# A change to a kernel

A Trainium2 kernel in raw Bass for eight cores. Each change is traced through the code before it is run; then its result is given, and at the end why.

## The inputs

From the reference program:

~~~python
kernel_name = 'mk_rec_standalone_d1_rec_r8_442ca6'
~~~

The reference program's inputs, by name, type and shape, before any split over the cores:

~~~text
r_input_ids: int32 [2048, 64]
L0_rec_item_emb: float32 [25001, 64]
L0_rec_pos_emb: float32 [64, 64]
L0_rec_ln1_g: float32 [2, 64]
L0_rec_ln1_b: float32 [2, 64]
L0_rec_Wq: float32 [2, 64, 64]
L0_rec_bq: float32 [2, 64]
L0_rec_Wk: float32 [2, 64, 64]
L0_rec_bk: float32 [2, 64]
L0_rec_Wv: float32 [2, 64, 64]
L0_rec_bv: float32 [2, 64]
L0_rec_ln2_g: float32 [2, 64]
L0_rec_ln2_b: float32 [2, 64]
L0_rec_W1: float32 [2, 64, 64]
L0_rec_b1: float32 [2, 64]
L0_rec_W2: float32 [2, 64, 64]
L0_rec_b2: float32 [2, 64]
L0_rec_lnf_g: float32 [64]
L0_rec_lnf_b: float32 [64]
L0_rec_out_item_emb: float32 [25000, 64]
~~~

## The kernel

This version passes the check below. Parts that the changes do not touch are left out, as marked.

~~~python
from contextlib import ExitStack
import concourse.bass as bass
from concourse import mybir
F32 = mybir.dt.float32
BF16 = mybir.dt.bfloat16
I32 = mybir.dt.int32
ALU = mybir.AluOpType
ACT = mybir.ActivationFunctionType
AX = mybir.AxisListType.X
P = 128
CORES = 8
LANES = 4
WIDE = 2
TILES = 8
PAIRS = TILES // 2
EPS = 1e-3
SEED = float(0x5F3759DF + 0xCB0000)
MASKED = -(2.0 ** 100)
class Steps:
    def __init__(self, sem, names):
        self.sem = sem
        self.per_pass = len(names)
        self.index = {name: i + 1 for i, name in enumerate(names)}
        assert len(self.index) == len(names)
    def at(self, n, *name):
        return n * self.per_pass + self.index[name]
    def start(self, n):
        return n * self.per_pass
def each(*names):
    return [(name, v) for name in names for v in range(WIDE)]
CHAIN = ("sum", "diff", "m2", "spread", "var64", "seed", "half", "times", "newton", "e1", "e2", "poly", "rstd")
def norm_steps(k):
    return [(name + k,) for name in CHAIN]
def recommender(nc, ids, item_emb, pos_emb, wqT, wkT, wv, w1, w2, cols, rows, out_emb, const, out):
    B, S = ids.shape
    NI, D = item_emb.shape
    NO = out_emb.shape[0]
    MASK_ID = NI - 1
    assert S == 64 and D == 64 and B % P == 0
    BATCH = 16 * LANES
    PASSES = B // BATCH
    T = B * S // P
    GROUPS = B // P
    TQ = T // P if T >= P else 1
    TR = min(T, P)
    HALF = NO // 2
    NSL = 500
    SLICES = NO // NSL
    STORES = GROUPS * SLICES // 2
    SBUFS = 7
    PG = P // BATCH
    SEQS = LANES * PASSES
    PER = 2
    LAG = 4
    RAWS = 4
    EL = 4
    PIECE = 4 * EL
    CHUNK = P * PIECE
    RAW_LOADS = -(-NO // CHUNK)
    ROUNDS = [(k, e) for k in range(RAW_LOADS) for e in range(2) if e == 0 or (k + 1) * CHUNK <= NO]
    assert HALF % NSL == 0 and (NO % CHUNK) % (2 * EL) == 0 and (NO % CHUNK) // (2 * EL) <= P
    ctx = ExitStack()
    with ctx:
        def sem(name):
            return ctx.enter_context(nc.semaphore(name))
        hid = ctx.enter_context(nc.sbuf_tensor("s_hid", [P, B], F32))
        embT = ctx.enter_context(nc.sbuf_tensor("s_embT", [P, HALF], F32))
        outs_all = ctx.enter_context(nc.sbuf_tensor("s_outs", [P, SBUFS * 2 * NSL], F32))
# ... lines 69 to 71 left out
        def sb(name, shape, dt=F32):
            return ph1.enter_context(nc.sbuf_tensor("s_" + name, shape, dt))
# ... lines 74 to 82 left out
        bd = {k: sb("bd_" + k, [P, P]) for k in ("m", "w1", "w2", "w1b", "w2b")}
# ... lines 84 to 88 left out
        LT = sb("LT", [P, LANES, 32])
        col = sb("col", [P, cols.shape[1]])
        row = sb("row", [P, 3, D])
# ... lines 92 to 100 left out
        LN = range(LANES)
        GR = range(LANES // WIDE)
        work = sb("work", [P, 14, 512])
        def slot(i):
            return work[:, i, :]
        def tiles(i):
            return work[:, i, :].rearrange("p (t f) -> p t f", f=D)
        tokens = sb("tokens", [P, SEQS, TILES, D])
        def SEQ(n, u):
            return tokens[:, n * LANES + u]
        G = [slot(v) for v in range(WIDE)]
        XN = [tiles(i) for i in (2, 3, 10, 11)]
        KT = [slot(i) for i in (4, 5, 8, 9)]
        QT = [slot(i) for i in (6, 7, 12, 13)]
        BLK = [sb(f"BLK{v}", [P, TILES, P]) for v in range(WIDE)]
        VG = sb("VG", [P, LANES, PAIRS, P])
        RES = [VG[:, u].rearrange("p x f -> p (x f)") for u in LN]
# ... lines 118 to 120 left out
        def S2N(u, n):
            spare = u < WIDE and n % 2
            return (S2Nb[:, u, :] if spare else S2[:, LANES + u, :]).rearrange("p (t f) -> p t f", f=D)
# ... lines 124 to 132 left out
        GP = PG * D
# ... lines 134 to 145 left out
        XLM = sb("XLM", [P, D])
# ... lines 147 to 163 left out
        X2 = ph1.enter_context(nc.sbuf_tensor("s_X2", [P, PASSES, D], F32))
        pl = [ph1.enter_context(nc.psum_tensor(f"pl{u}", [P, 512], F32)) for u in LN]
        pr = ph1.enter_context(nc.psum_tensor("pr", [P, 512], F32))
        pm = ph1.enter_context(nc.psum_tensor("pm", [P, 512], F32))
        po = [ph1.enter_context(nc.psum_tensor(f"po{i}", [P, 512], F32)) for i in range(2)]
        AT_Q, AT_XL, AT_T, AT_G = P, P + WIDE * TILES, 2 * P, 3 * P
# ... lines 170 to 193 left out
        act_g = [sem(f"act_g{g}") for g in GR]
        pe_g = [sem(f"pe_g{g}") for g in GR]
# ... lines 196 to 205 left out
        DZ = [Steps(dve_z[g], norm_steps("") + [("kflag",)]) for g in GR]
        DL = [Steps(dve_g[g], dve_steps) for g in GR]
        AL = [Steps(act_g[g], act_steps) for g in GR]
        PL = [Steps(pe_g[g], pe_steps) for g in GR]
        DR = Steps(dve_row, [("now",), ("kept",), ("xlm",), ("abn",)] + norm_steps("_a")
# ... lines 211 to 213 left out
        AR = Steps(act_row, [("qT",), ("exp",), ("a2T",)])
        PR = Steps(pe_row, [("xl",), ("qT",), ("g2",), ("s2",), ("flag",), ("p2T",), ("a2",), ("a2T",), ("o2",)])
# ... lines 216 to 220 left out
        DE = Steps(dve_end, end_steps)
        AE = Steps(act_end, [("yT",), ("hT",), ("fin",)])
        PE = Steps(pe_end, [("yT",), ("h",), ("o",), ("z",), ("fin",)])
# ... lines 224 to 227 left out
        LAST = PASSES - 1
        EARLY = 2 * 19
# ... lines 230 to 237 left out
        def bc(ap, w=D):
            return ap.unsqueeze(2).broadcast_to([ap.shape[0], ap.shape[1], w])
        zeros = [bd["m"], bd["w1"], bd["w2"], bdv, bdg, bd["w1b"], bd["w2b"], last_i, G2B, bv3, BLK[0], BLK[1], P2T,
                 kflag[0], kflag[1], LT, X2]
        CLEARED = len(zeros) + 1
        CLEARED_ALL = CLEARED + 2 * LANES
        LOADS = 20 + 2 * LANES
        CW = [("ident", ident), ("maskid", maskid), ("later", later), ("ksel", ksel), ("rsel", rsel), ("other", other),
              ("abrow", abrow), ("ab01", ab01)]
        SET_ACT = 5
        SET_IDX, SET_KEPT = 8, 9
        SET_DVE = SET_KEPT + 2 + 3 + 7 + 3 + 2
        FILL_FIRST = 4
        def setup_sp(sp):
            sp.dma_start(ids_in[0:TR], ids_tiles[:, 0], allow_slow_non_contiguous=True).then_inc(ids_loaded, 16)
            sp.dma_start(fill_row[:], item_emb[NI - 1:NI].broadcast_to([P, D])).then_inc(fill_in, 16)
            sp.dma_start(pos[0:S, :], pos_emb).then_inc(pos_in[0], 16)
# ... lines 255 to 265 left out
            for dst, src in plain[:2]:
                sp.dma_start(dst, src, allow_slow_non_contiguous=True).then_inc(loaded, 16)
            for dst, src in plain[2:]:
                sp.dma_start(dst, src, allow_slow_non_contiguous=True).then_inc(loaded, 16)
            sp.wait_ge(cleared, CLEARED)
            for dst, src in into:
                sp.dma_start(dst, src, allow_slow_non_contiguous=True).then_inc(loaded, 16)
            sp.wait_ge(idrow_clear, 1)
            for n in range(PASSES):
# ... lines 275 to 277 left out
        def emb_parts(load):
            left_over = NO - load * CHUNK
            return (P, PIECE) if left_over >= CHUNK else (left_over // (2 * EL), 2 * EL)
        def load_raw(act, load):
            n, items = emb_parts(load)
            if load >= RAWS:
                act.wait_ge(turned, ROUNDS.index((load - RAWS, 1)) + 1)
            act.dma_start(raw[load % RAWS][0:n, 0:items, :].rearrange("p a f -> p (a f)"),
                          out_emb[load * CHUNK:load * CHUNK + n * items].rearrange("(p a) f -> p (a f)", a=items)).then_inc(raw_in[load % RAWS], 16)
        def table_pe(pe, rounds):
            for r in rounds:
                load, e = ROUNDS[r]
                n, items = emb_parts(load)
                pe.wait_ge(raw_in[load % RAWS], 16 * (load // RAWS + 1))
                if r >= len(po):
                    pe.wait_ge(emb_put, r - len(po) + 1)
                for a in range(EL):
                    at = 2 * EL * e + 2 * a
                    m = nc.tensor.transpose(po[r % 2][:, a * P:a * P + n],
                                            raw[load % RAWS][0:n, at:at + 2, :].rearrange("p a f -> p (a f)"), ident[0:n, 0:n])
                m.then_inc(turned, 1)
        def table_act(act, rounds):
            for r in rounds:
                load, e = ROUNDS[r]
                n, items = emb_parts(load)
                at = load * CHUNK // 2
                act.wait_ge(turned, r + 1)
                nc.scalar.activation(embT[:, at:at + n * items // 2].rearrange("q (p a) -> q p a", a=items // 2)[:, :, EL * e:EL * e + EL],
                                     po[r % 2][:, :].rearrange("q (a p) -> q p a", a=EL)[:, 0:n, :], ACT.Copy).then_inc(emb_put, 1)
                if e == 1 and load + RAWS < RAW_LOADS:
                    load_raw(act, load + RAWS)
        def setup_act(act):
            act.dma_start(ident[:], const[:, 0:P]).then_inc(ident_in, 16)
            act.dma_start(cstage[:, 0:const.shape[1]], const[:, :]).then_inc(const_in, 16)
            act.wait_ge(set_pe, 2 + 4)
            nc.scalar.activation(bd["m"][0:D, 0:D], pr[0:D, 0:D], ACT.Copy, scale=0.125).then_inc(set_act, 1)
            nc.scalar.activation(bd["m"][D:P, D:P], pr[D:P, 0:D], ACT.Copy, scale=0.125).then_inc(set_act, 1)
            nc.scalar.activation(m2dup[:, 0:D], pr[0:D, 64:128], ACT.Copy, scale=0.125).then_inc(set_act, 1)
            nc.scalar.activation(m2dup[:, D:P], pr[0:D, 64:128], ACT.Copy, scale=0.125).then_inc(set_act, 1)
            nc.scalar.activation(cbias[:, :], pr[:, 128:130], ACT.Copy, scale=0.125).then_inc(set_act, 1)
        def setup_pool(pool):
            for t in zeros:
                nc.gpsimd.memset(t[:], 0).then_inc(cleared, 1)
            nc.gpsimd.memset(ones_b[:], 1.0).then_inc(cleared, 1)
            pool.wait_ge(cleared, CLEARED)
            for ab in range(2):
                for u in LN:
                    nc.gpsimd.memset(G2B[ab * D:ab * D + D, u, 16 + ab:17 + ab], 1.0).then_inc(cleared, 1)
            pool.wait_ge(cleared, CLEARED_ALL)
            pool.wait_ge(set_dve, SET_KEPT)
            for h in range(2):
                pool.wait_ge(pos_in[h], 16)
        def setup_pe(pe):
            pe.wait_ge(set_dve, 7)
            pe.wait_ge(ident_in, 16)
            nc.tensor.transpose(pl[0][:, 0:TR], idf[0:TR], ident[0:TR, 0:TR]).then_inc(set_pe, 1)
            nc.tensor.transpose(pl[1][:, 0:TR], idn[0:TR], ident[0:TR, 0:TR]).then_inc(set_pe, 1)
            pe.wait_ge(loaded, 16 * LOADS)
            nc.tensor.matmul(pr[:, 0:D], wq_d[:, 0, :], wk_s[:, 0, 0:D], start=True, stop=True).then_inc(set_pe, 1)
            nc.tensor.matmul(pr[0:D, D:P], wq_d[:, 1, 0:D], wk_s[:, 1, 0:D], start=True, stop=True).then_inc(set_pe, 1)
            for l in range(2):
                nc.tensor.matmul(pr[:, P + l:P + l + 1], wk_s[:, l, :], col[0:D, 5 + l:6 + l], start=True, stop=True).then_inc(set_pe, 1)
        def setup_dve(dve):
            nc.vector.memset(idrow, 0).then_inc(idrow_clear, 1)
            dve.wait_ge(ids_loaded, 16)
            k = [0]
            def done(ins):
                ins.then_inc(set_dve, 1)
                k[0] += 1
                dve.wait_ge(set_dve, k[0])
# ... lines 348 to 356 left out
            def fill(q):
                nc.vector.tensor_copy(tokens[:, q], fill_row[:].unsqueeze(1).broadcast_to([P, TILES, D])).then_inc(filled, 1)
# ... lines 359 to 366 left out
            def constants():
                dve.wait_ge(const_in, 16)
                at = 0
                for name, tile in CW:
                    if name != "ident":
                        nc.vector.tensor_copy(tile[:], cstage[:, at:at + tile.shape[1]]).then_inc(const_set, 1)
                    at += tile.shape[1]
            def weights(step):
                bv = row0[:, 2, :]
                if step == 0:
# ... lines 377 to 410 left out
            for step in range(15):
                weights(step)
            dve.wait_ge(ids_in_rows, 16 * LANES * PASSES)
            nc.vector.tensor_scalar(idflag[:].rearrange("p n f -> p (n f)"), idrow, float(MASK_ID), None, ALU.is_equal).then_inc(idflag_made, 1)
            assert k[0] == SET_DVE
        def all_set(engine):
            engine.wait_ge(loaded, 16 * LOADS)
            engine.wait_ge(cleared, CLEARED_ALL)
            engine.wait_ge(set_act, SET_ACT)
            engine.wait_ge(const_set, len(CW) - 1)
            engine.wait_ge(set_dve, SET_DVE)
            engine.wait_ge(idflag_made, 1)
        def sequence_made(engine, n, u):
            engine.wait_ge(seq_made, (n * LANES + u + 1) * (TILES // PER))
        def flat(tile, lo=0, hi=512):
            return tile.rearrange("p t f -> p (t f)")[:, lo:hi] if len(tile.shape) == 3 else tile[:, lo:hi]
        def turn(bank, tile, pairs=PAIRS):
            for x in range(pairs):
                m = nc.tensor.transpose(bank[:, x * P:(x + 1) * P], flat(tile, x * P, (x + 1) * P), ident[:])
            return m
        def end_pe(pe, c, step):
            if step == "yT":
                pe.wait_ge(dve_end, DE.at(c, "hatb"))
                m = nc.tensor.transpose(pm[:, 0:GP], cenE.rearrange("p t f -> p (t f)"), ident[:])
            elif step == "h":
                pe.wait_ge(act_end, AE.at(c, "yT"))
                m = nc.tensor.matmul(pm[:, 0:GP], bd["w1b"][:], yTE, start=True, stop=True)
            elif step == "o":
                pe.wait_ge(act_end, AE.at(c, "hT"))
                m = nc.tensor.matmul(pm[:, 0:GP], bd["w2b"][:], hTE, start=True, stop=True)
            elif step == "z":
                pe.wait_ge(dve_end, DE.at(c, "z"))
                m = nc.tensor.transpose(pm[:, 0:GP], zE, ident[:])
            else:
                pe.wait_ge(dve_end, DE.at(c, "hatc"))
                for i in range(PG):
                    m = nc.tensor.transpose(pm[:, i * P:(i + 1) * P], hatE[:, i, :], ident[:])
            m.then_inc(pe_end, 1)
        def end_act(act, c, step):
            act.wait_ge(pe_end, PE.at(c, {"hT": "h"}.get(step, step)))
            if step == "yT":
                m = nc.scalar.activation(yTE, pm[:, 0:GP], ACT.Identity, scale=col[:, 9:10], bias=col[:, 10:11])
            elif step == "hT":
                m = nc.scalar.activation(hTE, pm[:, 0:GP], ACT.Relu, bias=col[:, 7:8])
            else:
                m = nc.scalar.activation(finE, pm[:, 0:PG * P], ACT.Identity, scale=col[:, 12:13], bias=col[:, 13:14])
            m.then_inc(act_end, 1)
        def end_norm(dve, c, k, rows_in):
# ... lines 459 to 462 left out
            for name in CHAIN:
                norm_step(dve, name, {q: sz[q][:, 0, 0, 0:PG] for q in sz}, lambda i: bn[:, 0, 0, 0:PG, i],
                          dve_end, lambda step: DE.at(c, step + "_" + k))
            nc.vector.scalar_tensor_tensor(out=cenE, in0=bc(sz["sum"][:, 0, 0, 0:PG]), scalar=-0.5, in1=rows_in,
                                           op0=ALU.mult, op1=ALU.add).then_inc(dve_end, 1)
# ... lines 468 to 475 left out
        def end_dve(dve, c, step):
            if step == "b":
                if c == 0:
                    dve.wait_ge(pe_g[0], PL[0].at(LAST, "s2N", WIDE - 1))
                dve.wait_ge(dve_row, DR.at(PG * c + PG - 1, "x2"))
                end_norm(dve, c, "b", X2[:, PG * c:PG * c + PG, :])
# ... lines 482 to 494 left out
                    n = c * PG + i
                    m = nc.vector.tensor_copy(hid[:, n * BATCH:(n + 1) * BATCH].rearrange("p (u t s) -> p u s t", u=LANES, s=2),
                                              finE[:, i * P:(i + 1) * P].rearrange("p (u s t) -> p u s t", u=LANES, t=TILES)[:, :, 0:2, :])
                m.then_inc(dve_end, 1)
        def multiply(pe, group):
            for k in group:
                c, j, half = k // SLICES, k % SLICES // 2, k % 2
                b, use = home[k]
                if k % SLICES == 0:
                    pe.wait_ge(dve_end, DE.at(c, "hid"))
                    pe.wait_ge(emb_put, len(ROUNDS))
                if k == 0:
                    pe.wait_ge(act_g[0], AL[0].at(LAST, "s2N", WIDE - 1))
                if k == EARLY:
                    pe.wait_ge(act_g[1], AL[1].at(LAST, "s2N", WIDE - 1))
                if use > 1:
                    pe.wait_ge(left[b], use - 1)
                at = slice(half * D, half * D + D)
                nc.tensor.matmul(banks[b][:, 0:NSL], hid[at, c * P:(c + 1) * P], embT[at, j * NSL:(j + 1) * NSL],
                                 start=True, stop=True).then_inc(product, 1)
        def leave(engine, group):
            for k in group:
                b, use = home[k]
                q = k // 2
                if q >= SBUFS:
                    engine.wait_ge(stored[q % SBUFS], 16 * (q // SBUFS))
                engine.wait_ge(product, k + 1)
                to = outs[q % SBUFS].rearrange("p (n h) -> p n h", h=2)[:, :, k % 2]
                if engine is nc.scalar:
                    m = nc.scalar.activation(to, banks[b][:, 0:NSL], ACT.Copy)
                else:
                    m = nc.vector.tensor_copy(to, banks[b][:, 0:NSL])
                m.then_inc(left[b], 1)
        def half_pe(pe, first=None, second=None, zero=None, rows=None, done=None, end=None, slices={}, table=((), ())):
            def point(name):
                return slices.get(name, ())
            if first is not None:
                g, n = first
                lanes = [(v, g * WIDE + v) for v in range(WIDE)]
            if second is not None:
                g2, n2 = second
                lanes2 = [(v, g2 * WIDE + v) for v in range(WIDE)]
            if second is not None:
                for v, u in lanes2:
                    pe.wait_ge(dve_g[g2], DL[g2].at(n2, "prob", v))
                    turn(pl[u], XN[u]).then_inc(pe_g[g2], 1)
            if first is not None:
                for v, u in lanes:
                    if not (isinstance(n, int) and n == 0):
                        pe.wait_ge(act_g[g], AL[g].start(n))
                    sequence_made(pe, n, u)
                    turn(pl[u], SEQ(n, u)).then_inc(pe_g[g], 1)
            if rows is not None:
                for gg in GR:
                    pe.wait_ge(dve_g[gg], DL[gg].at(rows, "last", 1))
                if first is not None:
                    pe.wait_ge(dve_g[1 - g], DL[1 - g].at(n, "qs"))
                for u in LN:
                    m = nc.tensor.matmul(pm[32 * u:32 * u + 32, AT_XL:AT_XL + D], LT[:, u, :], dupI[:], start=True, stop=True)
                m.then_inc(pe_row, 1)
            table_pe(pe, table[0])
            if done is not None:
                multiply(pe, point("a2"))
                pe.wait_ge(dve_row, DR.at(done, "p2T", PAIRS - 1))
                for u in LN:
                    for x in range(PAIRS):
                        m = nc.tensor.matmul(pr[32 * u:32 * u + 32, 0:P], P2T[:, x, 32 * u:32 * u + 32],
                                             S2N(u, done)[:, 2 * x:2 * x + 2, :].rearrange("p t f -> p (t f)"),
                                             start=(x == 0), stop=(x == PAIRS - 1), skip_group_check=True)
                m.then_inc(pe_row, 1)
            if end is not None:
                end_pe(pe, end, "yT")
            if second is not None:
                for v, u in lanes2:
                    pe.wait_ge(act_g[g2], AL[g2].at(n2, "pB", v))
                    for t in range(TILES):
                        ab, x = t % 2, t // 2
                        m = nc.tensor.matmul(pl[u][64 * ab:64 * ab + 64, x * P:(x + 1) * P], VG[:, u, x, D * ab:D * ab + D], BLK[v][:, t, :],
                                             start=True, stop=True, skip_group_check=True)
                    m.then_inc(pe_g[g2], 1)
            if first is not None:
                for v, u in lanes:
                    pe.wait_ge(act_g[g], AL[g].at(n, "keyT", v))
                    pe.wait_ge(dve_g[g], DL[g].at(n, "hat1", v))
                    turn(pl[u], XN[u]).then_inc(pe_g[g], 1)
# ... lines 580 to 595 left out
            if second is not None:
                for v, u in lanes2:
                    pe.wait_ge(dve_g[g2], DL[g2].at(n2, "res1", v))
                    turn(pl[u], RES[u]).then_inc(pe_g[g2], 1)
            if end is not None:
# ... lines 601 to 604 left out
            if first is not None:
                for v, u in lanes:
                    pe.wait_ge(act_g[g], AL[g].at(n, "qT", v))
                    nc.tensor.matmul(pl[u][:], bd["m"][:], QT[u][:], start=True, stop=True).then_inc(pe_g[g], 1)
            if done is not None:
                pe.wait_ge(act_row, AR.at(done, "a2T"))
                nc.tensor.matmul(pr[:, P:P + D], rT[:], wv2[:], start=True, stop=True).then_inc(pe_row, 1)
                multiply(pe, point("o2"))
            def values(v, u):
                pe.wait_ge(act_g[g], AL[g].at(n, "g", v))
                nc.tensor.matmul(pl[u][:], ones_b[:], bv3[:], start=True, stop=False, skip_group_check=True)
                for x in range(PAIRS):
                    m = nc.tensor.matmul(pl[u][:, x * P:(x + 1) * P], KT[u][:, x * P:(x + 1) * P], bdv[:],
                                         start=False, stop=(x == PAIRS - 1), skip_group_check=True)
                m.then_inc(pe_g[g], 1)
            def query_sums():
                pe.wait_ge(act_g[g], AL[g].at(n, "kflagT"))
                for v, u in lanes:
                    for x in range(PAIRS):
                        at = AT_Q + v * TILES + 2 * x
                        m = nc.tensor.matmul(pm[:, at:at + 2], KT[u][:, x * P:(x + 1) * P], bdg[:],
                                             start=True, stop=True, skip_group_check=True)
                m.then_inc(pe_g[g], 1)
            def scores(v, u):
                pe.wait_ge(act_g[g], AL[g].at(n, "v", v))
                nc.tensor.matmul(pl[u][:], maskid[:], later[:], start=True, stop=False, skip_group_check=True)
                for x in range(PAIRS):
                    nc.tensor.matmul(pl[u][:, x * P:(x + 1) * P], ksel[32 * v:32 * v + TILES, x * P:(x + 1) * P],
                                     kflagT[g][32 * v:32 * v + TILES, :], start=False, stop=False, skip_group_check=True)
                for k in range(TILES):
                    for ab in range(2):
                        h = slice(64 * ab, 64 * ab + 64)
                        m = nc.tensor.matmul(pl[u][h, k * S:(k + 1) * S], G[v][h, k * S:(k + 1) * S], KT[u][h, k * S:(k + 1) * S],
                                             start=False, stop=(k == TILES - 1), skip_group_check=True)
                m.then_inc(pe_g[g], 1)
            if first is not None:
                values(*lanes[0])
                values(*lanes[1])
                query_sums()
                scores(*lanes[0])
            table_pe(pe, table[1])
            if rows is not None:
                pe.wait_ge(dve_row, DR.at(rows, "q"))
                if first is not None:
                    pe.wait_ge(dve_g[g], DL[g].at(n, "qs"))
                multiply(pe, point("q"))
                nc.tensor.transpose(pm[0:D, AT_T:AT_T + P], Q2[:], ident[:]).then_inc(pe_row, 1)
            if first is not None:
                scores(*lanes[1])
            if rows is not None:
                pe.wait_ge(act_row, AR.at(rows, "qT"))
                nc.tensor.matmul(pm[:, AT_G:AT_G + P], m2dup[:], rT[:], start=True, stop=True).then_inc(pe_row, 1)
                multiply(pe, point("s2"))
                pe.wait_ge(dve_row, DR.at(rows, "g2"))
                for u in LN:
                    m = nc.tensor.matmul(pr[32 * u:32 * u + 32, :], G2B[:, u, :], S2T[u][:], start=True, stop=False, skip_group_check=True)
                m.then_inc(pe_row, 1)
            if second is not None:
                for v, u in lanes2:
                    pe.wait_ge(dve_g[g2], DL[g2].at(n2, "hat2", v))
                    turn(pl[u], XN[u]).then_inc(pe_g[g2], 1)
            if rows is not None:
                multiply(pe, point("flag"))
                pe.wait_ge(dve_row, DR.at(rows, "flag2"))
                nc.tensor.matmul(pr[:], rsel[:], flag2[:], start=False, stop=False, skip_group_check=True)
                nc.tensor.matmul(pr[:], maskid[:], other[:], start=False, stop=True, skip_group_check=True).then_inc(pe_row, 1)
            if second is not None:
                for v, u in lanes2:
                    pe.wait_ge(act_g[g2], AL[g2].at(n2, "yT", v))
                    nc.tensor.matmul(pl[u][:], bd["w1"][:], QT[u][:], start=True, stop=True).then_inc(pe_g[g2], 1)
            if end is not None:
                multiply(pe, point("fin"))
                end_pe(pe, end, "fin")
            if second is not None:
                for v, u in lanes2:
                    pe.wait_ge(act_g[g2], AL[g2].at(n2, "hT", v))
                    nc.tensor.matmul(pl[u][:], bd["w2"][:], KT[u][:], start=True, stop=True).then_inc(pe_g[g2], 1)
            if second is not None:
                for v, u in lanes2:
                    pe.wait_ge(dve_g[g2], DL[g2].at(n2, "seq2", v))
                    for x in range(PAIRS):
                        m = nc.tensor.transpose(pl[u][:, x * P:(x + 1) * P], S2T[u][:, x * P:(x + 1) * P], ident[:])
                    m.then_inc(pe_g[g2], 1)
            if rows is not None:
                multiply(pe, point("p2T"))
                pe.wait_ge(act_row, AR.at(rows, "exp"))
                for x in range(PAIRS):
                    m = nc.tensor.transpose(pr[:, x * P:(x + 1) * P], P2[:, x * P:(x + 1) * P], ident[:])
                m.then_inc(pe_row, 1)
            multiply(pe, point("rest"))
        def half_act(act, first=None, second=None, zero=None, rows=None, done=None, end=None, slices={}, table=((), ())):
            def point(name):
                return slices.get(name, ())
            if second is not None:
                g2, n2 = second
                lanes2 = [(v, g2 * WIDE + v) for v in range(WIDE)]
                for v, u in lanes2:
                    act.wait_ge(pe_g[g2], PL[g2].at(n2, "pT", v))
                    for s in range(2):
                        h = slice(64 * s, 64 * s + 64)
                        nc.scalar.activation(BLK[v][h, :, h], pl[u][h, :].rearrange("p (k i) -> p k i", i=S),
                                             ACT.Copy).then_inc(act_g[g2], 1)
            if first is not None:
                g, n = first
                lanes = [(v, g * WIDE + v) for v in range(WIDE)]
                for v, u in lanes:
                    act.wait_ge(pe_g[g], PL[g].at(n, "keyT", v))
                    nc.scalar.activation(KT[u][:], pl[u][:], ACT.Copy).then_inc(act_g[g], 1)
            table_act(act, table[0])
            if end is not None:
                for step, at in (("yT", "h"), ("hT", "o")):
                    end_act(act, end, step)
                    leave(nc.scalar, point(at))
                leave(nc.scalar, point("z"))
            if first is not None:
                for v, u in lanes:
                    act.wait_ge(pe_g[g], PL[g].at(n, "hatT", v))
                    nc.scalar.activation(QT[u][:], pl[u][:], ACT.Identity, scale=col[:, 0:1], bias=col[:, 1:2]).then_inc(act_g[g], 1)
                act.wait_ge(pe_g[g], PL[g].at(n, "kflagT"))
                nc.scalar.activation(kflagT[g][:], pm[:, 0:P], ACT.Copy).then_inc(act_g[g], 1)
            if done is not None:
                leave(nc.scalar, point("a2"))
# ... lines 727 to 729 left out
            if first is not None:
                for v, u in lanes:
                    act.wait_ge(pe_g[g], PL[g].at(n, "g", v))
                    nc.scalar.activation(G[v][:], pl[u][:], ACT.Identity, bias=cbias[:, 0:1]).then_inc(act_g[g], 1)
            if first is not None:
                for v, u in lanes:
                    act.wait_ge(pe_g[g], PL[g].at(n, "v", v))
                    nc.scalar.activation(VG[:, u].rearrange("p x f -> p (x f)"), pl[u][:], ACT.Copy).then_inc(act_g[g], 1)
            table_act(act, table[1])
            if rows is not None:
                leave(nc.scalar, point("q"))
# ... lines 741 to 744 left out
            if second is not None:
                for v, u in lanes2:
                    act.wait_ge(pe_g[g2], PL[g2].at(n2, "yT", v))
                    nc.scalar.activation(QT[u][:], pl[u][:], ACT.Identity, scale=col[:, 2:3], bias=col[:, 3:4]).then_inc(act_g[g2], 1)
            def weights_exp(v, u):
                act.wait_ge(dve_g[g], DL[g].at(n, "shift", v))
                nc.scalar.activation(XN[u][:], XN[u][:], ACT.Exp).then_inc(act_g[g], 1)
            if first is not None:
                weights_exp(*lanes[0])
# ... lines 754 to 758 left out
            if second is not None:
                for v, u in lanes2:
                    act.wait_ge(pe_g[g2], PL[g2].at(n2, "h", v))
                    nc.scalar.activation(KT[u][:], pl[u][:], ACT.Relu, bias=col[:, 4:5]).then_inc(act_g[g2], 1)
            if first is not None and rows is not None:
                weights_exp(*lanes[1])
# ... lines 765 to 768 left out
            if second is not None:
                for v, u in lanes2:
                    act.wait_ge(pe_g[g2], PL[g2].at(n2, "s2N", v))
                    nc.scalar.activation(flat(S2N(u, n2)), pl[u][:], ACT.Copy).then_inc(act_g[g2], 1)
            leave(nc.scalar, point("rest"))
        def norm_step(dve, name, b, e, sem, at):
# ... lines 775 to 786 left out
            elif name == "seed":
                dve.wait_ge(sem, at("var64"))
                m = nc.vector.tensor_scalar(b["rho"].bitcast(I32), b["m2"].bitcast(I32), -0.5, SEED, ALU.mult, ALU.add)
            elif name == "half":
                dve.wait_ge(sem, at("seed"))
                m = nc.vector.scalar_tensor_tensor(out=b["tmp"], in0=b["rho"], scalar=-1.0 / 18, in1=b["rho"], op0=ALU.mult, op1=ALU.mult)
            elif name == "times":
                dve.wait_ge(sem, at("half"))
                m = nc.vector.tensor_tensor(b["tmp"], b["tmp"], b["m2"], ALU.mult)
            elif name == "newton":
# ... lines 797 to 810 left out
            m.then_inc(sem, 1)
        def half_dve(dve, first=None, second=None, zero=None, rows=None, done=None, end=None, slices={}, table=((), ())):
            if first is not None:
                g, n = first
                lanes = [(v, g * WIDE + v) for v in range(WIDE)]
                mine = slice(g * WIDE, (g + 1) * WIDE)
                for v, u in lanes:
                    dve.wait_ge(dve_z[g], DZ[g].at(n, "rstd"))
# ... lines 819 to 831 left out
            def row_chain(i):
                if rows is not None and i < len(CHAIN):
                    norm_step(dve, CHAIN[i], {q: rs[q][:] for q in rs}, lambda k: rbn[:, k:k + 1], dve_row,
                              lambda step: DR.at(rows, step + "_a"))
            def token_stats(v, u):
                sequence_made(dve, n0, u)
                for t in range(TILES):
                    m = nc.vector.bn_stats(bn[:, u, 1, t, :], SEQ(n0, u)[:, t, :])
                m.then_inc(dve_b[g0], 1)
            def attention_stats(v, u, chain):
                dve.wait_ge(pe_g[g2], PL[g2].at(n2, "xtok", v))
                for t in range(TILES):
                    m = nc.vector.bn_stats(bn[:, u, 0, t, :], pl[u][:, t * D:(t + 1) * D])
                    if t == TILES - 1:
                        m.then_inc(dve_g[g2], 1)
                    if t % 2:
                        row_chain(chain + t // 2)
            def residual(v, u):
                dve.wait_ge(pe_g[g2], PL[g2].at(n2, "pv", v))
                nc.vector.tensor_tensor(flat(RES[u]), pl[u][:], QT[u][:], ALU.add).then_inc(dve_g[g2], 1)
            def center(v, u):
                nc.vector.scalar_tensor_tensor(out=XN[u][:], in0=bc(sz["sum"][:, u, 0, :]), scalar=-0.5,
                                               in1=pl[u][:].rearrange("p (t f) -> p t f", f=D),
                                               op0=ALU.mult, op1=ALU.add).then_inc(dve_g[g2], 1)
            def scale(v, u):
                dve.wait_ge(dve_g[g2], DL[g2].at(n2, "cen2", v))
                nc.vector.tensor_tensor(XN[u][:], XN[u][:], bc(sz["rstd"][:, u, 0, :]), ALU.mult).then_inc(dve_g[g2], 1)
            def shifted_scores(v, u):
                dve.wait_ge(pe_g[g], PL[g].at(n, "s", v))
                nc.vector.tensor_reduce(st["max"][:, u, :], pl[u][:].rearrange("p (k j) -> p k j", j=S), AX, ALU.max).then_inc(dve_g[g], 1)
                dve.wait_ge(dve_g[g], DL[g].at(n, "max", v))
                nc.vector.scalar_tensor_tensor(out=XN[u][:], in0=pl[u][:].rearrange("p (k j) -> p k j", j=S), scalar=MASKED,
                                               in1=bc(st["max"][:, u, :]), op0=ALU.max, op1=ALU.subtract).then_inc(dve_g[g], 1)
            def query_mask(step):
# ... lines 866 to 876 left out
                elif step in ("e1", "e2"):
                    s = 0 if step == "e1" else 1
                    dve.wait_ge(dve_g[g], DL[g].at(n, "qtok"))
                    for ab in range(2):
                        nc.vector.tensor_copy(st["qrow"][64 * ab:64 * ab + 64, mine, s::2],
                                              st["qtok"][64 * s:64 * s + 64, mine, ab::2]).then_inc(dve_g[g], 1)
            def softmax_weights(v, u):
                dve.wait_ge(act_g[g], AL[g].at(n, "exp", v))
                nc.vector.tensor_reduce(st["den"][:, u, :], XN[u][:], AX, ALU.add).then_inc(dve_g[g], 1)
                dve.wait_ge(dve_g[g], DL[g].at(n, "den", v))
                nc.vector.reciprocal(st["rden"][:, u, :], st["den"][:, u, :]).then_inc(dve_g[g], 1)
                dve.wait_ge(dve_g[g], DL[g].at(n, "rden", v))
                nc.vector.tensor_tensor(st["rq"][:, u, :], st["rden"][:, u, :], st["qrow"][:, u, :], ALU.mult).then_inc(dve_g[g], 1)
                dve.wait_ge(dve_g[g], DL[g].at(n, "rq", v))
                nc.vector.tensor_tensor(XN[u][:], XN[u][:], bc(st["rq"][:, u, :]), ALU.mult).then_inc(dve_g[g], 1)
            def next_layer(v, u):
                dve.wait_ge(pe_g[g2], PL[g2].at(n2, "o", v))
                nc.vector.scalar_tensor_tensor(out=S2T[u], in0=pl[u][:], scalar=col[:, 8:9], in1=QT[u],
                                               op0=ALU.add, op1=ALU.add).then_inc(dve_g[g2], 1)
            def last_tokens():
                dve.wait_ge(dve_g[g2], DL[g2].at(n2, "seq2", WIDE - 1))
                if n2 > 0:
                    dve.wait_ge(pe_row, PR.at(n2 - 1, "xl"))
                for ab in range(2):
                    h = slice(64 * ab, 64 * ab + 64)
                    nc.vector.tensor_copy(LT[h, mine2, 0:16].rearrange("p u (s x a) -> p u s x a", s=2, a=2)[:, :, :, :, ab],
                                          S2[h, mine2, :].rearrange("p u (x s k) -> p u s x k", s=2, k=S)[:, :, :, :, S - 1]).then_inc(dve_g[g2], 1)
# ... lines 904 to 928 left out
            if second is not None:
                residual(*lanes2[0])
                row_chain(3)
                residual(*lanes2[1])
                row_chain(4)
                if end is not None:
                    end_dve(dve, end, "z")
                attention_stats(*lanes2[0], chain=5)
                attention_stats(*lanes2[1], chain=9)
            elif end is not None:
                end_dve(dve, end, "z")
# ... lines 940 to 942 left out
            if done is not None:
                dve.wait_ge(pe_row, PR.at(done, "o2"))
                nc.vector.tensor_tensor(X2a[:], pr[:, P:P + D], row[:, 2, :], ALU.add).then_inc(dve_row, 1)
                dve.wait_ge(dve_row, DR.at(done, "x2a"))
                nc.vector.scalar_tensor_tensor(out=X2[:, bass.ds(done, 1), :].rearrange("p n f -> p (n f)"), in0=X2a[:],
# ... lines 948 to 950 left out
            if second is not None:
                dve.wait_ge(dve_g[g2], DL[g2].at(n2, "bn2", WIDE - 1))
            if zero is not None:
                dve.wait_ge(dve_b[g0], n0 * WIDE + WIDE)
            if zero is not None or second is not None:
                gc, m = (g0, n0) if zero is not None else (g2, n2 + 1)
                of_group = slice(gc * WIDE, (gc + 1) * WIDE)
                kinds = slice(0 if second is not None else 1, 2 if zero is not None else 1)
            for name in CHAIN:
                if zero is not None or second is not None:
                    norm_step(dve, name, {q: sz[q][:, of_group, kinds, :] for q in sz}, lambda i: bn[:, of_group, kinds, :, i],
                              dve_z[gc], lambda step: DZ[gc].at(m, step))
                if first is not None:
                    query_mask(name)
# ... lines 965 to 969 left out
                elif name == "seed":
                    dve.wait_ge(dve_row, DR.at(rows, "hat"))
                    nc.vector.tensor_tensor(rhat[:], rhat[:], row[:, 0, :], ALU.mult).then_inc(dve_row, 1)
                elif name == "times":
                    dve.wait_ge(dve_row, DR.at(rows, "gain"))
                    nc.vector.tensor_tensor(Q2[:], rhat[:], row[:, 1, :], ALU.add).then_inc(dve_row, 1)
                elif name == "e1":
                    dve.wait_ge(dve_row, DR.at(rows, "q"))
                    nc.vector.tensor_reduce(rs["qsum"][:], Q2[:], AX, ALU.add).then_inc(dve_row, 1)
                elif name == "poly":
                    dve.wait_ge(dve_row, DR.at(rows, "qsum"))
                    nc.vector.tensor_scalar(rs["qm"][:], rs["qsum"][:], 0.0, None, ALU.not_equal).then_inc(dve_row, 1)
            if zero is not None:
                nc.vector.tensor_scalar(kflag[g0][:, 0:WIDE, 0:TILES], sz["sum"][:, of_group, 1, :], 0.0, None, ALU.is_equal).then_inc(dve_z[g0], 1)
            if second is not None:
                center(*lanes2[0])
                center(*lanes2[1])
            if rows is not None:
                dve.wait_ge(pe_row, PR.at(rows, "g2"))
# ... lines 989 to 991 left out
            if second is not None:
                scale(*lanes2[0])
                scale(*lanes2[1])
            if end is not None:
                end_dve(dve, end, "c")
# ... lines 997 to 1002 left out
                shifted_scores(*lanes[0])
            if rows is not None:
                dve.wait_ge(pe_row, PR.at(rows, "flag"))
                nc.vector.tensor_reduce(rs["max"][:], pr[:], AX, ALU.max).then_inc(dve_row, 1)
                dve.wait_ge(dve_row, DR.at(rows, "max"))
                nc.vector.tensor_scalar(rs["negmax"][:], rs["max"][:], -1.0, None, ALU.mult).then_inc(dve_row, 1)
            if first is not None:
                shifted_scores(*lanes[1])
                softmax_weights(*lanes[0])
                if rows is None:
                    softmax_weights(*lanes[1])
            if second is not None:
                next_layer(*lanes2[0])
                next_layer(*lanes2[1])
                last_tokens()
            if first is not None and rows is not None:
                softmax_weights(*lanes[1])
            if rows is not None:
                dve.wait_ge(act_row, AR.at(rows, "exp"))
                nc.vector.reciprocal(rs["rden"][:], rs["den"][:]).then_inc(dve_row, 1)
                dve.wait_ge(dve_row, DR.at(rows, "rden"))
                nc.vector.tensor_tensor(rs["ra"][:], rs["rden"][:], ab01[:, 0:1], ALU.mult).then_inc(dve_row, 1)
                nc.vector.tensor_tensor(rs["rb"][:], rs["rden"][:], ab01[:, 1:2], ALU.mult).then_inc(dve_row, 1)
                dve.wait_ge(pe_row, PR.at(rows, "p2T"))
                kn = kept_now[:].rearrange("p (u t) -> p u t", u=LANES).unsqueeze(2).broadcast_to([P, LANES, 2, TILES])
                for x in range(PAIRS):
                    nc.vector.tensor_tensor(P2T[:, x, :].rearrange("p (u s t) -> p u s t", u=LANES, t=TILES)[:, :, 0:2, :],
                                            pr[:, x * P:(x + 1) * P].rearrange("p (u s t) -> p u s t", u=LANES, t=TILES)[:, :, 0:2, :],
                                            kn, ALU.mult).then_inc(dve_row, 1)
        def cut(*counts, at):
            slices = {}
            for name, count in counts:
                slices[name] = range(at, at + count)
                at += count
            return slices
        SHARE = 5
        def share(i):
            mine = range(min(i * SHARE, len(ROUNDS)), min(i * SHARE + SHARE, len(ROUNDS)))
            return mine[0:2], mine[2:]
        TAIL = range(SLICES, GROUPS * SLICES)
        EVEN, ODD = TAIL[0::2], TAIL[1::2]
        def all_halves(half, engine):
            half(engine, zero=(0, 0))
            half(engine, first=(0, 0), zero=(1, 0))
            half(engine, first=(1, 0), second=(0, 0), zero=(0, 1), table=share(0))
            half(engine, first=(0, 1), second=(1, 0), zero=(1, 1), table=share(1))
            half(engine, first=(1, 1), second=(0, 1), zero=(0, 2), rows=0, table=share(2))
            for n in range(1, LAST - 1):
                half(engine, first=(0, n + 1), second=(1, n), zero=(1, n + 1), done=n - 1, table=share(2 * n + 1))
                half(engine, first=(1, n + 1), second=(0, n + 1), zero=(0, n + 2), rows=n, table=share(2 * n + 2))
            half(engine, first=(0, LAST), second=(1, LAST - 1), zero=(1, LAST), done=LAST - 2, table=share(2 * LAST - 1))
            half(engine, first=(1, LAST), second=(0, LAST), rows=LAST - 1)
            half(engine, second=(1, LAST), done=LAST - 1, end=0, slices=cut(("rest", 16), at=0))
            half(engine, rows=LAST, slices=cut(("q", 0), ("s2", 3), ("flag", 3), ("p2T", 4), ("rest", 2), at=16))
            half(engine, done=LAST, slices=cut(("a2", 2), ("o2", 8), at=28))
            half(engine, end=1, slices=cut(("h", 1), ("o", 1), ("z", 1), ("fin", 5), ("rest", 4), at=38))
        with nc.Block() as block:
            @block.sync
            def _(sp):
                setup_sp(sp)
                for q in range(STORES):
                    for item in (2 * q, 2 * q + 1):
                        sp.wait_ge(left[home[item][0]], home[item][1])
                    c, at = 2 * q // SLICES, 2 * q % SLICES * NSL
                    sp.dma_start(out[c * P:(c + 1) * P, at:at + 2 * NSL], outs[q % SBUFS]).then_inc(stored[q % SBUFS], 16)
                for b in range(SBUFS):
                    sp.wait_ge(stored[b], 16 * len(range(b, STORES, SBUFS)))
            @block.gpsimd
            def _(pool):
                setup_pool(pool)
                table_rows = pool.to_reg(NI)
                last_item = pool.alloc_register("last_item")
                pool.reg_sub(last_item, table_rows, 2)
                def gather(i):
                    q, t = i // TILES, i % TILES
                    if t == 0:
                        pool.wait_ge(filled, q + 1)
                    nc.gpsimd.indirect_dma_start(
                        out=tokens[:, q, t, :], out_offset=None, in_=item_emb,
                        in_offset=bass.IndirectOffsetOnAxis(ap=idx_all[:, i:i + 1], axis=0),
                        bounds_check=last_item, oob_is_err=False).then_inc(gathered[q % 2][t // PER], 16)
                def place(j):
                    q, t = j * PER // TILES, j * PER % TILES
                    here = tokens[:, q, t:t + PER, :]
                    pool.wait_ge(gathered[q % 2][t // PER], (q // 2 + 1) * (16 * PER))
                    nc.gpsimd.tensor_tensor(here, here, pos[:].unsqueeze(1).broadcast_to([P, PER, D]), ALU.add).then_inc(pos_added, 1)
                    pool.wait_ge(pos_added, j + 1)
                    nc.gpsimd.tensor_tensor(here, here, bc(kept_all[:, j * PER:(j + 1) * PER]), ALU.mult).then_inc(seq_made, 1)
                GATHERS = SEQS * TILES
                for i in range(GATHERS + LAG):
                    if i < GATHERS:
                        gather(i)
                    if i >= LAG and (i - LAG) % PER == PER - 1:
                        place((i - LAG) // PER)
            @block.scalar
            def _(act):
                setup_act(act)
                all_set(act)
                for load in range(RAWS):
                    load_raw(act, load)
                all_halves(half_act, act)
                leave(nc.scalar, EVEN)
            @block.tensor
            def _(pe):
                setup_pe(pe)
                all_set(pe)
                all_halves(half_pe, pe)
                multiply(pe, TAIL)
            @block.vector
            def _(dve):
                setup_dve(dve)
                all_set(dve)
                all_halves(half_dve, dve)
                leave(nc.vector, ODD)
def _constants():
    import numpy as np
    p = np.arange(P)
    half, i = p // 64, p % 64
    ident = np.eye(P)
    key = np.arange(512)
# ... lines 1123 to 1129 left out
    same = (rt[:, None] // 2 == key[None, :] // P) & (rs[:, None] == (key[None, :] % P) // 64)
    other = ~same & used[:, None]
    abrow = (half[:, None] == (rt % 2)[None, :]) & used[None, :]
    ab01 = (rt[:, None] % 2 == np.arange(2)[None, :])
    parts = [ident, MASKED * ident, later, MASKED * ksel, MASKED * rsel, other, abrow, ab01]
    return np.concatenate([np.asarray(x, np.float32) for x in parts], axis=1)
def kernel(**inputs):
# ... lines 1137 to 1139 left out
    x = {k.replace("L0_rec_", ""): np.asarray(v) for k, v in inputs.items()}
    two = lambda v: np.concatenate([v, v])
    cols = np.stack([two(v) for v in (x["ln1_g"][0], x["ln1_b"][0], x["ln2_g"][0], x["ln2_b"][0], x["b1"][0],
                                      x["bq"][0], x["bq"][1], x["b1"][1], x["b2"][0], x["ln2_g"][1], x["ln2_b"][1],
                                      x["b2"][1], x["lnf_g"], x["lnf_b"])], axis=1)
    rows = np.stack([x["ln1_g"][0], x["ln1_b"][0], x["bv"][0], x["ln1_g"][1], x["ln1_b"][1], x["bv"][1]])
    arrays = {
        "ids": x["r_input_ids"], "item_emb": x["item_emb"], "pos_emb": x["pos_emb"],
        "wqT": x["Wq"].transpose(0, 2, 1), "wkT": x["Wk"].transpose(0, 2, 1), "wv": x["Wv"], "w1": x["W1"], "w2": x["W2"],
        "cols": cols, "rows": rows, "out_emb": x["out_item_emb"], "const": _constants(),
    }
# ... lines 1151 to 1154 left out
    aps = [nc.dram_tensor(f"in_{k}", (v[0] if k == "ids" else v).shape, mybir.dt.from_np(v.dtype), kind="ExternalInput").ap() for k, v in arrays.items()]
    users = x["r_input_ids"].shape[0] // CORES
    shape = (users, x["out_item_emb"].shape[0])
    out = nc.dram_tensor("out_scores", shape, F32, kind="ExternalOutput").ap()
# ... lines 1159 to 1162 left out
~~~

## The check

Each version is built for the chip and then run in the instruction-level simulator with its race detector on. The run must end, and the outputs must be finite and agree with the reference within bounds. A version can fail by a data race, a semaphore race, a deadlock, NaN or inf, wrong values, a read of memory that it has not written, or a refusal by the build. The simulator fills memory that was never written with NaN and refuses most reads of bytes that still belong to an earlier tile.

## Change 1, to the kernel above

~~~diff
--- before.py
+++ after.py
@@ -534,6 +534,18 @@
             if second is not None:
                 g2, n2 = second
                 lanes2 = [(v, g2 * WIDE + v) for v in range(WIDE)]
+            def quarters(weights, from_tiles, columns):
+                for turn_of in range(2):
+                    for row in range(2):
+                        v = row ^ turn_of
+                        u = lanes2[v][1]
+                        hr = slice(D * row, D * row + D)
+                        for c in range(2):
+                            src, dst = columns(row, c)
+                            m = nc.tensor.matmul(pl[u][D * c:D * c + D, dst], weights[hr, hr], from_tiles[u][hr, src],
+                                                 start=True, stop=True, skip_group_check=True)
+                        if turn_of == 1:
+                            m.then_inc(pe_g[g2], 1)
             if second is not None:
                 for v, u in lanes2:
                     pe.wait_ge(dve_g[g2], DL[g2].at(n2, "prob", v))
@@ -669,16 +681,14 @@
                 nc.tensor.matmul(pr[:], rsel[:], flag2[:], start=False, stop=False, skip_group_check=True)
                 nc.tensor.matmul(pr[:], maskid[:], other[:], start=False, stop=True, skip_group_check=True).then_inc(pe_row, 1)
             if second is not None:
-                for v, u in lanes2:
-                    pe.wait_ge(act_g[g2], AL[g2].at(n2, "yT", v))
-                    nc.tensor.matmul(pl[u][:], bd["w1"][:], QT[u][:], start=True, stop=True).then_inc(pe_g[g2], 1)
+                pe.wait_ge(act_g[g2], AL[g2].at(n2, "yT", WIDE - 1))
+                quarters(bd["w1"], QT, lambda ab, c: (slice(c * 256, c * 256 + 256), slice(ab * 256, ab * 256 + 256)))
             if end is not None:
                 multiply(pe, point("fin"))
                 end_pe(pe, end, "fin")
             if second is not None:
-                for v, u in lanes2:
-                    pe.wait_ge(act_g[g2], AL[g2].at(n2, "hT", v))
-                    nc.tensor.matmul(pl[u][:], bd["w2"][:], KT[u][:], start=True, stop=True).then_inc(pe_g[g2], 1)
+                pe.wait_ge(act_g[g2], AL[g2].at(n2, "hT", WIDE - 1))
+                quarters(bd["w2"], KT, lambda ab, c: (slice(c * 256, c * 256 + 256), slice(ab * 256, ab * 256 + 256)))
             if second is not None:
                 for v, u in lanes2:
                     pe.wait_ge(dve_g[g2], DL[g2].at(n2, "seq2", v))
~~~

### Trace

1. The diff, hunk by hunk.
 - Hunk 1 adds `quarters(weights, from_tiles, columns)` inside `half_pe`. It issues 8 matmuls with K = 64, M = 64, N = 256 into the PSUM tensors `pl[u]` of the two lanes of group `g2`, and puts `then_inc(pe_g[g2], 1)` on a matmul when `turn_of == 1`.
 - Hunk 2 replaces the per-lane wait on "yT" and the `bd["w1"]` matmul (QT to pl). It now waits once, on "yT" of lane `WIDE - 1`, and calls `quarters` on QT.
 - Hunk 2 does the same for "hT", `bd["w2"]` and KT.
 - No tensor or semaphore is added and no shape changes.

2. Arithmetic of the layout. Do the exchanged halves come back to their places? The old product was block diagonal: rows 0:64 and rows 64:128 of `pl[u]` each got w1.T times the same rows of QT. The new one writes `pl[u][D*c:D*c+D, dst]` from `from_tiles[u][hr, src]`, with src = c*256.. and dst = row*256...
 - Row 0, c 0: rows 0:64, columns 0:256 to the same place.
 - Row 0, c 1: rows 0:64, columns 256:512 to rows 64:128, columns 0:256.
 - Row 1, c 0: rows 64:128, columns 0:256 to rows 0:64, columns 256:512.
 - Row 1, c 1: rows 64:128, columns 256:512 to the same place.

 So the w1 result has its two off-diagonal quarters exchanged. The Relu uses `bias=col[:, 4:5]`, and `cols` is built with `two(v)`, so both partition halves carry the same bias. The w2 call exchanges the same quarters again, which restores the layout for `next_layer`. This closes: values are right if every read sees finished data.

3. Operands. Weights `[hr, hr]` and moving `[hr, src]` both start at partition 0 or 64, and the output starts at 0 or 64. The Trainium skill's TensorE page takes the row tile from the operands' start partition and the column tile from the output's, at 0/32/64/96, so these are legal. Each output is 256 fp32 = 1024 bytes inside one 2 KiB bank. The diagonal blocks of `bd["w1"]` and `bd["w2"]` are filled by loads listed in lines that are left out. The old full block-diagonal product needed both of them, under the same names, after `all_set`.

4. Accumulation flags. Each of the 8 matmuls is `start=True, stop=True`. A later start in the same bank clears written bits and not data, and no quarter is accumulated, so each keeps its finished values. This closes.

5. Waits in front. "yT" lane 1 is the later ACT increment on `act_g[g2]`. The ScalarE queue is strict FIFO, and the wait needs the total of both increments, so both QT tiles are written and both `pl` banks read. The wait on "hT" lane 1 covers both KT tiles in the same way. No input race arises before the matmuls.

6. Increment count. The old code gave one increment per lane for "h" and one per lane for "o". `quarters` gives an increment when `turn_of == 1`, for row 0 and row 1: two per call. The totals match `each(...)` with WIDE = 2, so later counts do not drift and no wait starves.

7. Which lane does each increment stand for? Take `half(engine, first=(1, 0), second=(0, 0), ...)`: g2 = 0, lanes2 = [(0, 0), (1, 1)]. With `v = row ^ turn_of`:
 - turn 0, row 0: v = 0, `pl[0]` columns 0:256, no increment.
 - turn 0, row 1: v = 1, `pl[1]` columns 256:512, no increment.
 - turn 1, row 0: v = 1, `pl[1]` columns 0:256, first increment.
 - turn 1, row 1: v = 0, `pl[0]` columns 256:512, second increment.

 The first increment therefore says that lane 1 is complete. Lane 0 still lacks columns 256:512 on both partition halves.

8. The reader of the first increment. `half_act` has, for v = 0: `act.wait_ge(pe_g[g2], PL[g2].at(n2, "h", v))`, then `nc.scalar.activation(KT[u][:], pl[u][:], ACT.Relu, bias=col[:, 4:5])`. The value for ("h", 0) is reached by the first increment. ScalarE then reads all 512 columns of `pl[0]` while TensorE still has to issue or finish two matmuls into `pl[0][0:64, 256:512]` and `pl[0][64:128, 256:512]`. Could another wait hold ScalarE back? The printed line waits on that value alone. Those two matmuls come after the first increment on PE and before the second, and their first completion signal is the second increment, which ScalarE needs only for lane 1. Nothing orders the read with the writes.

9. The opposite direction: might PE wait for that read? The next PE wait on ACT in this block is "hT" lane `WIDE - 1`, after all 8 matmuls. So the write and the read of one bank are unordered on every schedule. The PSUM page also names a write beside a read of one bank and quadrant as a collision.

10. The w2 call repeats it. `next_layer` on DVE waits for `PL[g2].at(n2, "o", v)` with v = 0 and reads `pl[u][:]` of lane 0, while the last two w2 matmuls still write its columns 256:512.

11. A middle and a last trip. For second=(1, n), lanes2 = [(0, 2), (1, 3)]: the first increment closes `pl[3]`, and ACT's first read is `pl[2]`. For second=(1, LAST) the increment order is the same. The fault is in every pass.

12. Row tiles. Turn 0 row 1 writes `pl[1]` from row tile 64, and turn 1 row 0 writes `pl[1]` from row tile 0 straight after, in the same bank and partitions. The skill's PSUM page says that two TensorE writes from different row tiles of one tiling mode into one bank × quadrant raise a collision if they overlap, and no semaphore separates these. That is a second possible conflict of the same class.

13. Weighing. The layout, flags, operands and counts close. The first fault met is ACT's Relu read of lane 0's bank after an increment that signals lane 1, in the first half with a `second`. It is present on every schedule as an unordered pair. The row-tile overlap ranks behind it and falls in the same class. Wrong values could follow, but the race detector should report the access first. The forecast is a data race on `pl[0]`.

Verdict before the run: it fails with a data race (chance of passing: 4 in 100).

### Result

The version failed with a data race.

~~~text
PsumBankConflict: PSUM bank conflict (core 0): PE WRITE(pl1) and the earlier PE WRITE(pl1) both use PSUM bank 1, partitions 0-31, and nothing orders them: the earlier instruction is PE instruction #227 and engine PE is only synchronized with PE instructions through #224. PSUM collision: two Tensor Engine matmuls from different row tiles (stationary operands at SBUF partitions 64 and 0, tiling mode 64x64) write the same PSUM bank quadrant (partitions 0-63 and 0-63) without ordering. The PE array runs different row tiles of one tiling mode concurrently; on trn2 this is NRT error 1004 (PSUM_COLLISION) at 4 or more fp32 columns per matmul and silently wrong sums at 1-2 columns.
Prior Instruction I-1633 :  PE Matmult out=[dt.float32@pl1_set+256:[[512, 64], [1, 256]]] in=[dt.float32@s_work_set+462336:[[7168, 64], [1, 256]], dt.float32@s_bd_w1_set+8256:[[128, 64], [1, 64]]] start_tensor_calc=True stop_tensor_calc=True tile_size=(64, 64) tile_position=(64, 0) 
Current Instruction I-1635 :  PE Matmult out=[dt.float32@pl1_set:[[512, 64], [1, 256]]] in=[dt.float32@s_work_set+3584:[[7168, 64], [1, 256]], dt.float32@s_bd_w1_set:[[128, 64], [1, 64]]] start_tensor_calc=True stop_tensor_calc=True tile_size=(64, 64) tile_position=(0, 0) 
Prior Instruction Traceback:
  File 
~~~

## Trying a fix

Step 12 found this fault. On pl1, instruction I-1633 (tile_position 64, columns from 256) and I-1635 (tile_position 0, columns from 0) are turn 0 row 1 and turn 1 row 0. The lane 0 bank has the same clash, and steps 7 to 10 found the swapped increments, also mended here.

~~~diff
--- before.py
+++ after.py
@@ -535,15 +535,11 @@
                 g2, n2 = second
                 lanes2 = [(v, g2 * WIDE + v) for v in range(WIDE)]
-            def quarters(weights, from_tiles, columns):
-                for turn_of in range(2):
+            def quarters(weights, from_tiles):
+                for c in range(2):
                     for row in range(2):
-                        v = row ^ turn_of
-                        u = lanes2[v][1]
                         hr = slice(D * row, D * row + D)
-                        for c in range(2):
-                            src, dst = columns(row, c)
-                            m = nc.tensor.matmul(pl[u][D * c:D * c + D, dst], weights[hr, hr], from_tiles[u][hr, src],
-                                                 start=True, stop=True, skip_group_check=True)
-                        if turn_of == 1:
+                        m = nc.tensor.matmul(pl[lanes2[row][1]][D * c:D * c + D, :], weights[hr, hr], from_tiles[lanes2[c][1]][hr, :],
+                                             start=True, stop=True, skip_group_check=True)
+                        if c == 1:
                             m.then_inc(pe_g[g2], 1)
             if second is not None:
@@ -683,5 +679,5 @@
             if second is not None:
                 pe.wait_ge(act_g[g2], AL[g2].at(n2, "yT", WIDE - 1))
-                quarters(bd["w1"], QT, lambda ab, c: (slice(c * 256, c * 256 + 256), slice(ab * 256, ab * 256 + 256)))
+                quarters(bd["w1"], QT)
             if end is not None:
                 multiply(pe, point("fin"))
@@ -689,5 +685,5 @@
             if second is not None:
                 pe.wait_ge(act_g[g2], AL[g2].at(n2, "hT", WIDE - 1))
-                quarters(bd["w2"], KT, lambda ab, c: (slice(c * 256, c * 256 + 256), slice(ab * 256, ab * 256 + 256)))
+                quarters(bd["w2"], KT)
             if second is not None:
                 for v, u in lanes2:
~~~

Each bank now gets one row tile: bank `row`, half `c` holds lane `c`, half `row`. The w2 call repeats that exchange and restores the layout, and `col[:, 4:5]` is equal in both halves. Two increments remain, first for lane 0's bank, then lane 1's. Each output is 512 fp32, one bank. The remaining risk is a rule for matmuls of different column tiles or an alias in left-out lines; it looks small. Chance of passing: 88 in 100.

The patched version passed the check.

The run confirms that four 512-column matmuls per call of `quarters`, one row tile per bank, pass the check; the patched version was not run on a chip. It cures the fault without adding a wait, and keeps the 64-row split with both row tiles in turn. It gives up the 256-column quarters and the exchange of column halves. The increment order changed in the same patch, so no run tested that part alone.

## Why change 1 failed

Disjoint columns do not help: the Trainium skill's PSUM page makes software order two row tiles of one tiling mode that write one bank × quadrant, and matmuls completing in program order does not exempt them. Before the change, one full 128-row matmul filled each lane's bank, so no second row tile existed. A chip would be exposed too: the page measures error 1004 at 4 or more fp32 columns, and these matmuls have 256. The chip case was not run.

The trace in hindsight. Step 12 names the reported pair, but the trace ranked it second. Step 13 is false: "The first fault met is ACT's Relu read of lane 0's bank". The two PE writes meet before the first increment is even issued. Its forecast of a race "on `pl[0]`" is wrong for the same reason: the report names `pl1`.

Steps 7 to 10 describe a second real fault in the printed code, which the run stopped too early to show. The patched version lacks it: bank 0 is complete at the first increment and bank 1 at the second, as ACT and DVE expect.

Step 12 gives only `pl[1]`. `pl[0]` has the same pattern, row tile 0 in turn 0 and row tile 64 in turn 1.

To carry over. When a full matmul is split into 64-row pieces, list the row tile, bank and output partitions of each in issue order, and look for two different row tiles of one tiling mode writing one bank quadrant with no wait that orders them. Then check which lane is complete at each increment.
